# A change to a kernel

A Trainium2 kernel in raw Bass. Each change is traced through the code before it is run; then its result is given, and at the end why.

## The inputs

From the reference program:

~~~python
kernel_name = 'mk_hybrid_d1_jaxref_r8_e00b52'
~~~

The reference program's inputs, by name, type and shape:

~~~text
L0_attn_a_x: float32 [8, 512, 128]
L0_attn_a_w_qkv: float32 [3072, 128]
L0_attn_a_w_fproj: float32 [64, 32]
L0_attn_a_b_fproj: float32 [64]
L0_attn_a_w_out: float32 [128, 1024]
L0_attn_a_b_out: float32 [128]
L0_attn_b_wq: float32 [128, 128]
L0_attn_b_bq: float32 [128]
L0_attn_b_wk: float32 [128, 128]
L0_attn_b_bk: float32 [128]
L0_attn_b_wv: float32 [128, 128]
L0_attn_b_bv: float32 [128]
L0_attn_b_wo: float32 [128, 128]
L0_attn_b_bo: float32 [128]
L0_ffn_w1: float32 [512, 128]
L0_ffn_b1: float32 [512]
L0_ffn_w2: float32 [128, 512]
L0_ffn_b2: float32 [128]
~~~

## The kernel

This version passes the check below. Parts that the changes do not touch are left out, as marked.

~~~python
from contextlib import ExitStack
import numpy as np
import concourse.bass as bass
from concourse import mybir
F32 = mybir.dt.float32
F16 = mybir.dt.float16
ALU = mybir.AluOpType
ACT = mybir.ActivationFunctionType
AX = mybir.AxisListType
P = 128
BATCH, SEQ, DIM = 8, 512, 128
TOKENS = BATCH * SEQ
TILES = TOKENS // P
BLOCK = 512
TPB = BLOCK // P
BLOCKS = TOKENS // BLOCK
EPS = 1e-5
WSCALE = 64.0
A_HEADS, A_HEAD = 16, 64
A_INNER = A_HEADS * A_HEAD
A_PAIRS = A_HEADS // 2
# ... lines 22 to 24 left out
B_HEADS, B_HEAD, CHUNK = 16, 8, 128
CHUNKS = SEQ // CHUNK
B_GROUPS = B_HEADS // 4
B_SCALE = float(B_HEAD) ** -0.5
HIDDEN = 512
HT = HIDDEN // P
def at_least(eng, sem, value):
    if not isinstance(value, int) or value > 0:
        eng.wait_ge(sem, value)
# ... lines 34 to 36 left out
    def sb(self, name, shape, dt):
        return self.ctx.enter_context(self.nc.sbuf_tensor(f"{self.tag}_{name}", shape, dt))
    def ps(self, name, shape):
        return self.ctx.enter_context(self.nc.psum_tensor(f"{self.tag}_{name}", shape, F32))
    def sem(self, name):
        return self.ctx.enter_context(self.nc.semaphore(f"{self.tag}_{name}"))
class Norm:
    def __init__(self, s, ident, minus_half, bank):
        self.ident, self.minus_half, self.bank = ident, minus_half, bank
# ... lines 46 to 61 left out
        half, st = DIM // 2, self.stats
# ... lines 63 to 96 left out
def three_products(pe, out, stat_hi, stat_lo, mov_hi, mov_lo, first=True, last=True):
    pe.matmul(out, stat_hi, mov_hi, start=first, stop=False)
    pe.matmul(out, stat_hi, mov_lo, start=False, stop=False)
    return pe.matmul(out, stat_lo, mov_hi, start=False, stop=last)
def prepare(nc, d, x_all, ident, minus_half, wa, wf, wb):
    SLICE = 5 * A_INNER // BLOCKS
# ... lines 103 to 140 left out
        done = s.sem("done")
# ... lines 142 to 189 left out
            dve.tensor_reduce(wf["alpha1"][:], w1_raw[:], AX.X, ALU.add,
                              apply_absolute_value=True).then_inc(alpha1_sum, 1)
# ... lines 192 to 197 left out
            dve.tensor_scalar(wf["alpha1"][:], wf["alpha1"][:], 1.0 / DIM, None, ALU.mult).then_inc(done, 1)
# ... lines 199 to 253 left out
def attention_a(nc, x_all, ident, wa):
# ... lines 255 to 257 left out
    HQ = 2
    HEADCOLS = A_HEAD + 1
    Q_COPIES, K_COPIES = 8, 4
    with ExitStack() as ctx:
# ... lines 262 to 270 left out
        v_hi = s.sb("v_hi", [P, 2, TPB, 2, HEADCOLS], F16)
        v_lo = s.sb("v_lo", [P, 2, TPB, 2, A_HEAD], F16)
# ... lines 273 to 276 left out
        inv_sum = s.sb("inv_sum", [P, 2, HQ], F32)
        heads_out = s.sb("heads_out", [P, 2, TPB, P], F32)
# ... lines 279 to 282 left out
        pv = s.ps("pv", [P, 4, P])
        side = s.ps("side", [P, SEQ])
# ... lines 285 to 290 left out
        pv_ready = s.sem("pv_ready")
        inv_ready = s.sem("inv_ready")
        pv_taken = s.sem("pv_taken")
        side_ready = s.sem("side_ready")
# ... lines 295 to 335 left out
        def is_last(g, steps=1):
            return isinstance(g, int) and g >= STEPS - steps
        def is_first(g):
            return isinstance(g, int) and g == 0
# ... lines 340 to 375 left out
            def project_v(n):
                w = bass.ds(n % A_PAIRS * P, P)
                for t in range(TPB):
                    x = bass.ds(n // A_PAIRS * SEQ + t * P, P)
                    done = three_products(pe, side[:, t * P:(t + 1) * P], xt_hi[:, x], xt_lo[:, x],
                                          w_hi[:, V, w], w_lo[:, V, w])
                done.then_inc(side_ready, 1)
# ... lines 383 to 515 left out
            def value_full(n, count):
                act.wait_ge(side_ready, count + 1)
                at_least(act, v_split, n)
                act.activation(v_full[:], side[:], ACT.Copy, scale=1.0 / WSCALE).then_inc(v_copied, 1)
            def value_hi(n, par):
                act.wait_ge(v_copied, n + 1)
                at_least(act, pv_ready, 4 * n - 4)
                act.activation(v_hi[:, par, :, :, 0:A_HEAD], v_full[:].rearrange("p (t h c) -> p t h c", t=TPB, h=2),
                               ACT.Copy).then_inc(v_hi_ready, 1)
# ... lines 525 to 556 left out
        def _(pool):
# ... lines 558 to 568 left out
            def value_lo(n, par):
                pool.wait_ge(v_hi_ready, n + 1)
                pool.tensor_tensor(v_lo[:, par, :, :, :].rearrange("p t h c -> p (t h) c"),
                                   v_full[:].rearrange("p (a c) -> p a c", c=A_HEAD),
                                   v_hi[:, par, :, :, 0:A_HEAD].rearrange("p t h c -> p (t h) c"),
                                   ALU.subtract).then_inc(v_split, 1)
# ... lines 575 to 586 left out
            def ahead():
# ... lines 588 to 595 left out
        def _(dve):
# ... lines 597 to 605 left out
            def normalise(g, par, u):
                h, half = u // 2, u % 2
# ... lines 608 to 621 left out
            def add_out(p, count, before):
                dve.wait_ge(side_ready, count + 1)
                dve.wait_ge(side_taken, before)
                x4 = x_all[:, bass.ds(p // A_PAIRS * TPB, TPB), :].rearrange("p t c -> p (t c)")
# ... lines 626 to 652 left out
            def ahead():
# ... lines 654 to 664 left out
def feed_forward(nc, x_all, ident, minus_half, w, tag):
    with ExitStack() as ctx:
# ... lines 667 to 669 left out
        hidden = s.sb("hidden", [P, 2, HT, BLOCK], F32)
        hidden_hi = s.sb("hidden_hi", [P, 2, HT, BLOCK], F16)
        hidden_lo = s.sb("hidden_lo", [P, 2, HT, BLOCK], F16)
        scaled = s.sb("scaled", [P, TPB, DIM], F32)
        turn_bank = s.ps("turn_bank", [P, BLOCK])
        up = s.ps("up", [P, HT, BLOCK])
        down = s.ps("down", [P, TPB, DIM])
        norm = Norm(s, ident, minus_half, turn_bank)
        up_ready = s.sem("up_ready")
        gelu_ready = s.sem("gelu_ready")
        hidden_hi_ready = s.sem("hidden_hi_ready")
        hidden_split = s.sem("hidden_split")
        down_ready = s.sem("down_ready")
        down_free = s.sem("down_free")
        scaled_ready = s.sem("scaled_ready")
        summed = s.sem("summed")
        def x_block(n):
# ... lines 687 to 695 left out
        def has(n):
            return not isinstance(n, int) or n < BLOCKS
        block = ctx.enter_context(nc.Block())
        @block.tensor
        def _(pe):
            def expand(n, par):
                pe.wait_ge(norm.xt_ready, n + 1)
                for j in range(HT):
                    if not (isinstance(n, int) and n == 0):
                        pe.wait_ge(gelu_ready, HT * n - HT + j + 1)
                    hid = slice(j * P, (j + 1) * P)
                    pe.matmul(up[:, j, :], w["sign1"][:, hid], xt_hi[:, par, :], start=True, stop=False)
                    pe.matmul(up[:, j, :], w["sign1"][:, hid], xt_lo[:, par, :], start=False,
                              stop=True).then_inc(up_ready, 1)
            def contract(n, par):
                pe.wait_ge(hidden_split, HT * n + HT)
                pe.wait_ge(down_free, n + 1)
                for t in range(TPB):
                    tok = slice(t * P, (t + 1) * P)
                    for j in range(HT):
                        pe.matmul(down[:, t, :], hidden_hi[:, par, j, tok], w["sign2"][:, j, :], start=(j == 0),
                                  stop=False)
                        mm = pe.matmul(down[:, t, :], hidden_lo[:, par, j, tok], w["sign2"][:, j, :], start=False,
                                       stop=(j == HT - 1))
                mm.then_inc(down_ready, 1)
            def step(n, par):
                if has(n + 1):
                    expand(n + 1, 1 - par)
                if has(n + 2):
                    norm.pe_turn(pe, n + 2)
                contract(n, par)
            norm.pe_turn(pe, 0)
            expand(0, 0)
            norm.pe_turn(pe, 1)
            steps(pe, step)
        @block.scalar
        def _(act):
            def activate(n, par):
                at_least(act, down_free, n)
                for j in range(HT):
                    act.wait_ge(up_ready, HT * n + j + 1)
                    act.activation(hidden[:, par, j, :], up[:, j, :], ACT.Gelu, bias=w["b1"][:, j:j + 1],
                                   scale=w["alpha1"][:, j:j + 1]).then_inc(gelu_ready, 1)
                    act.wait_ge(gelu_ready, HT * n + j + 1)
                    act.activation(hidden_hi[:, par, j, :], hidden[:, par, j, :], ACT.Copy).then_inc(hidden_hi_ready, 1)
            def step(n, par):
                if has(n + 1):
                    activate(n + 1, 1 - par)
                if has(n + 2):
                    norm.act_hi(act, n + 2, xt_hi[:, par, :])
            norm.act_hi(act, 0, xt_hi[:, 0, :])
            norm.act_hi(act, 1, xt_hi[:, 1, :])
            activate(0, 0)
            steps(act, step)
        @block.gpsimd
        def _(pool):
            def split(n, par):
                for j in range(HT):
                    pool.wait_ge(hidden_hi_ready, HT * n + j + 1)
                    pool.tensor_tensor(hidden_lo[:, par, j, :], hidden[:, par, j, :], hidden_hi[:, par, j, :],
                                       ALU.subtract).then_inc(hidden_split, 1)
            def step(n, par):
                if has(n + 4):
                    norm.pool_rstd(pool, n + 4)
                if has(n + 1):
# ... lines 761 to 764 left out
            steps(pool, step)
        @block.vector
        def _(dve):
            def combine(n):
                x4 = x_block(n)
                dve.wait_ge(summed, n + 1)
                dve.wait_ge(down_ready, n + 1)
                dve.tensor_tensor(scaled[:], down[:], w["alpha2"][:].unsqueeze(1).to_broadcast([P, TPB, DIM]),
                                  ALU.mult).then_inc(down_free, 1)
                dve.tensor_tensor(x4, x4, w["b2"][:].unsqueeze(1).to_broadcast([P, TPB, DIM]),
                                  ALU.add).then_inc(scaled_ready, 1)
                dve.wait_ge(down_free, n + 2)
                dve.wait_ge(scaled_ready, n + 1)
                dve.tensor_tensor(x4, x4, scaled[:], ALU.add).then_inc(summed, 1)
            def lower(n, par):
                norm.dve_lo(dve, n, xt_hi[:, par, :], xt_lo[:, par, :])
            def step(n, par):
                if has(n + 2):
                    lower(n + 2, par)
                if has(n + 3):
                    norm.dve_apply(dve, n + 3, x_block(n + 3))
                if has(n + 4):
                    norm.dve_moments(dve, n + 4, x_block(n + 4))
                combine(n)
            dve.sem_inc(down_free, 1)
            dve.sem_inc(summed, 1)
            norm.dve_moments(dve, 0, x_block(0))
            for n in range(3):
                norm.dve_apply(dve, n, x_block(n))
                norm.dve_moments(dve, n + 1, x_block(n + 1))
                if n < 2:
                    lower(n, n)
            steps(dve, step)
def attention_b(nc, x_all, ident, minus_half, w):
    SEQS = BATCH
    UNITS = 2 * CHUNKS
# ... lines 801 to 808 stand in the diff
        xt_hi = s.sb("xt_hi", [P, SEQ], F16)
        xt_lo = s.sb("xt_lo", [P, SEQ], F16)
        xm = s.sb("xm", [P, CHUNKS], F32)
        xm_hi = s.sb("xm_hi", [P, CHUNKS], F16)
        xm_lo = s.sb("xm_lo", [P, CHUNKS], F16)
        full = s.sb("full", [P, B_GROUPS, SEQ], F32)
        lower = s.sb("lower", [P, B_GROUPS, SEQ], F16)
        q_stack = s.sb("q_stack", [P, 2, B_GROUPS, SEQ], F16)
        k_stack = s.sb("k_stack", [P, B_GROUPS, SEQ], F16)
        k_heads = s.sb("k_heads", [P, 2, B_GROUPS, 4, SEQ], F16)
        km_full = s.sb("km_full", [P, B_GROUPS, CHUNKS], F32)
# ... lines 820 to 823 left out
        v_hi = s.sb("v_hi", [P, 2, CHUNKS, B_HEADS, VC], F16)
        v_lo = s.sb("v_lo", [P, 2, CHUNKS, B_HEADS, B_HEAD], F16)
        vm_full = s.sb("vm_full", [INTER, DIM], F32)
# ... lines 827 to 832 left out
        inter_inv = s.sb("inter_inv", [P, INTER], F32)
        inter_probs = s.sb("inter_probs", [P, CHUNKS + 1, INTER], F32)
        at_hi = s.sb("at_hi", [INTER, SEQ], F16)
        at_lo = s.sb("at_lo", [INTER, SEQ], F16)
        inter_out = s.sb("inter_out", [P, 2, CHUNKS, DIM], F32)
        neg_max = s.sb("neg_max", [P, 2, UH], F32)
        probs = s.sb("probs", [P, 2, UH, CHUNK], F32)
# ... lines 840 to 854 stand in the diff
        scores_ready = s.sem("scores_ready")
        max_ready = s.sem("max_ready")
        exp_ready = s.sem("exp_ready")
# ... lines 858 to 860 left out
        pv_ready = s.sem("pv_ready")
        inv_ready = s.sem("inv_ready")
        intra_ready = s.sem("intra_ready")
        out_ready = s.sem("out_ready")
# ... lines 865 to 874 left out
        inter_steps = s.sem("inter_steps")
        inter_exp_ready = s.sem("inter_exp_ready")
        at_hi_ready = s.sem("at_hi_ready")
# ... lines 878 to 900 stand in the diff
            return isinstance(b, int) and b == SEQS - 1
        def is_first(b):
            return isinstance(b, int) and b == 0
        def run(eng, ahead, step, tail):
            ahead()
            step(0, 0)
            with eng.Fori(0, (SEQS - 4) // 2) as i:
# ... lines 908 to 920 left out
        def _(pe):
            def bank_free(n, item):
                _, by_dve, by_act = uses(n, item)
                at_least(pe, dve_took, by_dve)
                at_least(pe, act_took, by_act)
            def turn_x(n):
                bank_free(n, "xt")
                pe.wait_ge(norm.normed_ready, TPB * n + TPB)
                for t in range(TPB):
                    mm = pe.transpose(side[:, t * P:(t + 1) * P], norm.normed[:, t, :], ident[:])
                mm.then_inc(side_ready, 1)
            def project(name, g, n):
                bank_free(n, f"{name}{g}")
                rows = slice(g * P, (g + 1) * P)
# ... lines 935 to 947 stand in the diff
                    tok = slice(c * P, (c + 1) * P)
                    mm = three_products(pe, side[:, tok], xt_hi[:, tok], xt_lo[:, tok], w["v_hi"][:], w["v_lo"][:])
                mm.then_inc(side_ready, 1)
            def inter_scores(n, par):
                bank_free(n, "si")
                pe.wait_ge(stack_ready, 8 * n + 8)
                pe.wait_ge(km_steps, 6 * n + 6)
                for c in range(CHUNKS):
                    for g in range(B_GROUPS):
                        at = (c * B_GROUPS + g) * 16
                        mm = pe.matmul(side[:, at:at + 16], q_stack[:, par, g, c * P:(c + 1) * P],
# ... lines 959 to 972 stand in the diff
                pe.wait_ge(inter_steps, 5 * n + 5)
                for c in range(CHUNKS):
                    mm = pe.transpose(side[:, c * P:(c + 1) * P],
                                      inter_probs[:, c:c + 2, :].rearrange("p c i -> p (c i)"), ident[:])
                mm.then_inc(side_ready, 1)
            def inter_product(n):
                bank_free(n, "io")
                pe.wait_ge(vm_steps, 2 * n + 2)
                for c in range(CHUNKS):
                    tok = slice(c * P, (c + 1) * P)
                    mm = three_products(pe, side[:, tok], at_hi[:, tok], at_lo[:, tok], vm_hi[:], vm_lo[:])
# ... lines 984 to 990 stand in the diff
            def project_out(p):
                bank_free(p, "op")
                for c in range(CHUNKS):
                    tok = slice(c * P, (c + 1) * P)
                    mm = three_products(pe, side[:, tok], ot_hi[:, tok], ot_lo[:, tok], w["o_hi"][:], w["o_lo"][:])
                mm.then_inc(side_ready, 1)
            def score(b, par, u):
                c, half = u // 2, u % 2
# ... lines 999 to 1002 left out
                for j in range(2):
                    g = 2 * half + j
                    mm = pe.matmul(scores[:, u % 2, 4 * j:4 * j + 4, :], q_stack[:, par, g, c * P:(c + 1) * P],
                                   k_heads[:, par, g, :, c * P:(c + 1) * P], start=True, stop=True)
                mm.then_inc(scores_ready, 1)
            def turn(b, u):
                pe.wait_ge(exp_ready, UH * (UNITS * b + u + 1))
                at_least(pe, pt_split, UNITS * b + u)
                for h in range(UH):
                    mm = pe.transpose(pt[:, h, :], probs[:, u % 2, h, :], ident[:])
                mm.then_inc(pt_ready, 1)
            def values(b, par, u):
                c, half = u // 2, u % 2
                if u == 0:
                    pe.wait_ge(v_split, b + 1)
                pe.wait_ge(pt_split, UNITS * b + u + 1)
                at_least(pe, intra_ready, UNITS * b + u)
                for h in range(UH):
                    hh = UH * half + h
                    p_hi, p_lo = pt_hi[:, u % 2, h, :], pt_lo[:, u % 2, h, :]
                    pe.matmul(pv[:, h, 0:VC], p_hi, v_hi[:, par, c, hh, :], start=True, stop=False)
                    pe.matmul(pv[:, h, 0:B_HEAD], p_hi, v_lo[:, par, c, hh, :], start=False, stop=False)
                    mm = pe.matmul(pv[:, h, 0:VC], p_lo, v_hi[:, par, c, hh, :], start=False, stop=True)
                mm.then_inc(pv_ready, 1)
            def step(b, par):
                nxt = 1 - par
# ... lines 1029 to 1043 stand in the diff
                    if not (is_last(b) and u >= UNITS - 2):
                        score(b2, par if u < UNITS - 2 else nxt, u2)
                    if not is_last(b):
                        second_of[u]()
                    if u == 6 and not is_first(b):
                        turn_out(b - 1, nxt)
                    if u > 0:
# ... lines 1051 to 1058 stand in the diff
                    for g in range(B_GROUPS):
                        project(name, g, 0)
                key_means(0)
# ... lines 1062 to 1069 stand in the diff
                values(SEQS - 1, 1, UNITS - 1)
                turn_out(SEQS - 1, 1)
                project_out(SEQS - 1)
            run(pe, ahead, step, tail)
        @block.scalar
        def _(act):
            def x_hi(n):
                act.wait_ge(side_ready, all_of(n, "xt") + 1)
                act.activation(xt_hi[:], side[:], ACT.Copy).then_inc(norm.hi_ready, 1)
            def biased(name, g, n):
                i = g + (0 if name == "k" else B_GROUPS)
                act.wait_ge(side_ready, all_of(n, f"{name}{g}") + 1)
                at_least(act, stack_ready, 8 * n + i - 3)
                act.activation(full[:, g, :], side[:], ACT.Identity, bias=w[f"bias_{name}"][:, g:g + 1],
                               scale=(1.0 if name == "k" else B_SCALE) / WSCALE).then_inc(act_took, 1)
            def inter_exps(n):
                act.wait_ge(inter_steps, 5 * n + 2)
                act.activation(inter_exp[:], inter[:], ACT.Exp).then_inc(inter_exp_ready, 1)
            def inter_hi(n):
                act.wait_ge(side_ready, all_of(n, "at") + 1)
                act.activation(at_hi[:], side[0:INTER, :], ACT.Copy).then_inc(at_hi_ready, 1)
            def inter_copy(n, par):
                act.wait_ge(side_ready, all_of(n, "io") + 1)
                act.activation(inter_out[:, par, :, :].rearrange("p c f -> p (c f)"), side[:],
                               ACT.Copy).then_inc(act_took, 1)
# ... lines 1095 to 1097 left out
            def value_hi(n, par):
                act.wait_ge(dve_took, uses(n, "v")[1] + 1)
                at_least(act, pv_ready, UNITS * (n - 1))
                act.activation(v_hi[:, par, :, :, 0:B_HEAD],
                               v_full[:].rearrange("p c (h e) -> p c h e", h=B_HEADS),
                               ACT.Copy).then_inc(v_hi_ready, 1)
            def exps(b, u):
                act.wait_ge(max_ready, UNITS * b + u + 1)
                at_least(act, pt_ready, UNITS * b + u - 1)
                for h in range(UH):
                    act.activation(probs[:, u % 2, h, :], scores[:, u % 2, h, :], ACT.Exp,
                                   bias=neg_max[:, u % 2, h:h + 1]).then_inc(exp_ready, 1)
            def probs_hi(b, u):
                act.wait_ge(pt_ready, UNITS * b + u + 1)
                at_least(act, pv_ready, UNITS * b + u - 1)
                act.activation(pt_hi[:, u % 2, :, :], pt[:], ACT.Copy).then_inc(pt_hi_ready, 1)
            def step(b, par):
                nxt = 1 - par
                n = b + 1
                none = lambda: None
# ... lines 1118 to 1127 stand in the diff
                        exps(*unit_after(b, u, 1))
                    if not is_last(b):
# ... lines 1130 to 1137 stand in the diff
                for name in ("k", "q"):
                    for g in range(B_GROUPS):
# ... lines 1140 to 1147 stand in the diff
        def _(pool):
            def add_bias(n):
                pool.wait_ge(norm.normed_ready, TPB * n + TPB)
                x4 = x_block(n)
                pool.tensor_tensor(x4, x4, w["bias_o"][:].unsqueeze(1).to_broadcast([P, TPB, DIM]),
                                   ALU.add).then_inc(bias_added, 1)
            def stack_k(g, n):
                pool.wait_ge(k_lower_ready, B_GROUPS * n + g + 1)
                at_least(pool, k_heads_ready, 4 * n)
                pool.tensor_tensor(k_stack[:, g, :], full[:, g, :], lower[:, g, :], ALU.subtract).then_inc(stack_ready, 1)
            def stack_q(g, n, par):
                pool.wait_ge(act_took, uses(n, f"q{g}")[2] + 1)
                pool.tensor_tensor(lower[:, g, :], full[:, g, :], w["lower_rows"][:, 1:2].to_broadcast([P, SEQ]),
                                   ALU.mult).then_inc(q_lower_ready, 1)
                pool.wait_ge(q_lower_ready, B_GROUPS * n + g + 1)
# ... lines 1163 to 1175 left out
            def ahead():
# ... lines 1177 to 1185 left out
        def _(dve):
            def x_lo_and_sums(n):
                dve.wait_ge(norm.hi_ready, n + 1)
                dve.tensor_tensor(xt_lo[:], side[:], xt_hi[:], ALU.subtract).then_inc(norm.xt_ready, 1)
                dve.tensor_reduce(xm[:], side[:].rearrange("p (c t) -> p c t", c=CHUNKS), AX.X,
                                  ALU.add).then_inc(dve_took, 1)
            def x_means(n):
                dve.wait_ge(dve_took, uses(n, "xt")[1] + 1)
                dve.tensor_scalar(xm_hi[:], xm[:], 1.0 / CHUNK, None, ALU.mult).then_inc(xm_split, 1)
# ... lines 1195 to 1197 left out
            def lower_k(g, n):
                dve.wait_ge(act_took, uses(n, f"k{g}")[2] + 1)
                dve.tensor_scalar(lower[:, g, :], full[:, g, :], w["lower_rows"][:, 0:1], None,
                                  ALU.mult).then_inc(k_lower_ready, 1)
            def heads_of_k(n, par, heads):
                dve.wait_ge(stack_ready, 8 * n + B_GROUPS)
                if not is_first(n):
                    at_least(dve, scores_ready, UNITS * (n - 1))
                for r in heads:
# ... lines 1207 to 1219 stand in the diff
                dve.tensor_tensor(flat(km_stack), flat(km_full), flat(km_lower), ALU.subtract).then_inc(km_steps, 1)
                dve.wait_ge(km_steps, 6 * n + 2)
                for r in range(4):
                    dve.tensor_scalar(km_heads[:, :, r, :], km_stack[:], w["head_rows"][:, r:r + 1], None,
                                      ALU.mult).then_inc(km_steps, 1)
            def value_full(n):
                dve.wait_ge(side_ready, all_of(n, "v") + 1)
                if not is_first(n):
                    dve.wait_ge(v_split, n)
                dve.scalar_tensor_tensor(out=v_full[:], in0=side[:].rearrange("p (c f) -> p c f", c=CHUNKS),
                                         scalar=1.0 / WSCALE,
                                         in1=w["bias_v"][:].unsqueeze(1).to_broadcast([P, CHUNKS, DIM]),
                                         op0=ALU.mult, op1=ALU.add).then_inc(dve_took, 1)
            def value_lo(n, par):
                dve.wait_ge(v_hi_ready, n + 1)
                dve.tensor_tensor(v_lo[:, par, :, :, :].rearrange("p c h e -> p (c h) e"),
                                  v_full[:].rearrange("p c (h e) -> p (c h) e", h=B_HEADS),
                                  v_hi[:, par, :, :, 0:B_HEAD].rearrange("p c h e -> p (c h) e"),
                                  ALU.subtract).then_inc(v_split, 1)
            def inter_shift(n):
                dve.wait_ge(side_ready, all_of(n, "si") + 1)
                quads = lambda t: t[:].rearrange("p (i j) -> p i j", j=CHUNKS)
                if not is_first(n):
                    dve.wait_ge(inter_exp_ready, n)
                dve.tensor_tensor(inter[:], side[:, 0:CHUNKS * INTER], w["causal"][:], ALU.add).then_inc(dve_took, 1)
                dve.wait_ge(dve_took, uses(n, "si")[1] + 1)
                dve.tensor_reduce(inter_max[:], quads(inter), AX.X, ALU.max).then_inc(inter_steps, 1)
                dve.wait_ge(inter_steps, 5 * n + 1)
                dve.tensor_tensor(quads(inter), quads(inter),
                                  inter_max[:].unsqueeze(2).to_broadcast([P, INTER, CHUNKS]),
                                  ALU.subtract).then_inc(inter_steps, 1)
            def inter_normalise(n):
                quads = lambda t: t[:].rearrange("p (i j) -> p i j", j=CHUNKS)
                dve.wait_ge(inter_exp_ready, n + 1)
                dve.tensor_reduce(inter_sum[:], quads(inter_exp), AX.X, ALU.add).then_inc(inter_steps, 1)
                dve.wait_ge(inter_steps, 5 * n + 3)
                dve.reciprocal(inter_inv[:], inter_sum[:]).then_inc(inter_steps, 1)
                dve.wait_ge(inter_steps, 5 * n + 4)
                dve.tensor_tensor(inter_probs[:, 0:CHUNKS, :].rearrange("p c (i j) -> p (c i) j", j=CHUNKS), quads(inter_exp),
# ... lines 1259 to 1269 stand in the diff
            def inter_lo(n):
                dve.wait_ge(at_hi_ready, n + 1)
                dve.tensor_tensor(at_lo[:], side[0:INTER, :], at_hi[:], ALU.subtract).then_inc(dve_took, 1)
            def out_lo(p):
                dve.wait_ge(ot_hi_ready, p + 1)
                dve.tensor_tensor(ot_lo[:], side[:], ot_hi[:], ALU.subtract).then_inc(dve_took, 1)
            def add_out(p):
                dve.wait_ge(side_ready, all_of(p, "op") + 1)
                dve.wait_ge(bias_added, p + 1)
                x4 = x_block(p)
                dve.scalar_tensor_tensor(out=x4, in0=side[:].rearrange("p (t f) -> p t f", t=TPB),
                                         scalar=1.0 / WSCALE, in1=x4, op0=ALU.mult, op1=ALU.add).then_inc(dve_took, 1)
            def maxima(b, u):
                dve.wait_ge(scores_ready, UNITS * b + u + 1)
# ... lines 1284 to 1286 left out
            def probs_lo(b, u):
                dve.wait_ge(pt_hi_ready, UNITS * b + u + 1)
                dve.tensor_tensor(pt_lo[:, u % 2, :, :], pt[:], pt_hi[:, u % 2, :, :],
                                  ALU.subtract).then_inc(pt_split, 1)
            def normalise(b, par, u):
                c, half = u // 2, u % 2
# ... lines 1293 to 1321 stand in the diff
                        early[u]()
                    b2, u2 = unit_after(b, u, 2)
                    if not (is_last(b) and u >= UNITS - 2):
                        maxima(b2, u2)
                    if u == 7 and not is_first(b):
                        add_out(b - 1)
                    if not is_last(b):
                        late[u]()
                    if u > 0:
# ... lines 1331 to 1336 stand in the diff
                        if u == 4:
                            norm.dve_apply(dve, b + 2, x_block(b + 2))
            def ahead():
                dve.memset(v_hi[:], 1.0).then_inc(ones_set, 1)
                dve.memset(inter_probs[:, CHUNKS, :], 0.0).then_inc(ones_set, 1)
                norm.dve_moments(dve, 0, x_block(0))
                norm.dve_apply(dve, 0, x_block(0))
# ... lines 1344 to 1346 left out
                for g in range(B_GROUPS):
                    lower_k(g, 0)
                norm.dve_apply(dve, 1, x_block(1))
                heads_of_k(0, 0, range(4))
                means_of_k(0)
                value_full(0)
# ... lines 1353 to 1364 stand in the diff
def program(nc, d, out):
    with ExitStack() as ctx:
        s = Space(nc, ctx, "m")
# ... lines 1368 to 1370 left out
        INTER = B_HEADS * CHUNKS
        wf = {"sign1": s.sb("sign1", [P, HIDDEN], F16), "sign2": s.sb("sign2", [P, HT, DIM], F16),
              "alpha1": s.sb("alpha1", [P, HT], F32), "alpha2": s.sb("alpha2", [P, DIM], F32),
              "b1": s.sb("b1", [P, HT], F32), "b2": s.sb("b2", [P, DIM], F32)}
        wb = {"k_hi": s.sb("k_hi", [P, HIDDEN], F16), "k_lo": s.sb("k_lo", [P, HIDDEN], F16),
              "q_hi": s.sb("q_hi", [P, HIDDEN], F16), "q_lo": s.sb("q_lo", [P, HIDDEN], F16),
              "v_hi": s.sb("v_hi", [P, DIM], F16), "v_lo": s.sb("v_lo", [P, DIM], F16),
              "o_hi": s.sb("o_hi", [P, DIM], F16), "o_lo": s.sb("o_lo", [P, DIM], F16),
              "bias_k": s.sb("bias_k", [P, B_GROUPS], F32), "bias_q": s.sb("bias_q", [P, B_GROUPS], F32),
              "bias_v": s.sb("bias_v", [P, DIM], F32), "bias_o": s.sb("bias_o", [P, DIM], F32),
              "lower_rows": s.sb("lower_rows", [P, 2], F32), "head_rows": s.sb("head_rows", [P, 4], F32),
              "mean_select": s.sb("mean_select", [P, CHUNKS, INTER], F16),
              "causal": s.sb("causal", [P, CHUNKS * INTER], F32),
              "own_head": s.sb("own_head", [INTER, DIM], F32)}
# ... lines 1385 to 1402 left out
def layouts(a):
# ... lines 1404 to 1408 left out
    kinds = [wq, wq[:, order], wk, wk[:, order], wv]
# ... lines 1410 to 1464 left out
~~~

## The check

Each version is built for the chip and then run in the instruction-level simulator with its race detector on. The run must end, and the outputs must be finite and agree with the reference within bounds. A version can fail by a data race, a semaphore race, a deadlock, NaN or inf, wrong values, a read of memory that it has not written, or a refusal by the build. The simulator fills memory that was never written with NaN and refuses most reads of bytes that still belong to an earlier tile.

## Change 1, to the kernel above

~~~diff
--- before.py
+++ after.py
@@ -801,8 +801,9 @@
     UH = B_HEADS // 2
     VC = B_HEAD + 1
     INTER = B_HEADS * CHUNKS
-    SIDE = ("xt", "k0", "k1", "k2", "k3", "q0", "q1", "q2", "q3", "km", "v", "si", "vm", "ot", "op", "at", "io")
+    SIDE = ("xt", "k0", "k1", "k2", "k3", "q0", "q1", "q2", "q3", "v", "at", "si", "io", "ot", "op")
     ACT_TAKES = ("k0", "k1", "k2", "k3", "q0", "q1", "q2", "q3", "io")
+    OWN = ("at", "io")
     OUTPUT = ("ot", "op")
     with ExitStack() as ctx:
         s = Space(nc, ctx, "b")
@@ -840,15 +841,19 @@
         pt_hi = s.sb("pt_hi", [P, 2, UH, CHUNK], F16)
         pt_lo = s.sb("pt_lo", [P, 2, UH, CHUNK], F16)
         inv_sum = s.sb("inv_sum", [P, UH], F32)
-        intra_out = s.sb("intra_out", [P, UH, B_HEAD], F32)
         heads_out = s.sb("heads_out", [P, 2, CHUNKS, DIM], F32)
         ot_hi = s.sb("ot_hi", [P, SEQ], F16)
         ot_lo = s.sb("ot_lo", [P, SEQ], F16)
         scores = s.ps("scores", [P, 2, UH, CHUNK])
         pt = s.ps("pt", [P, UH, CHUNK])
-        pv = s.ps("pv", [P, UH, 64])
+        small = s.ps("small", [P, SEQ])
+        pv = small[:, 0:UH * VC].rearrange("p (h e) -> p h e", h=UH)
+        k_means = small[:, 128:128 + B_GROUPS * CHUNKS]
+        v_means = small[0:INTER, 256:256 + DIM]
         side = s.ps("side", [P, SEQ])
         norm = Norm(s, ident, minus_half, side)
+        means_ready = s.sem("means_ready")
+        means_taken = s.sem("means_taken")
         side_ready = s.sem("side_ready")
         dve_took = s.sem("dve_took")
         act_took = s.sem("act_took")
@@ -878,23 +883,16 @@
         ot_hi_ready = s.sem("ot_hi_ready")
         bias_added = s.sem("bias_added")
         ones_set = s.sem("ones_set")
-        def uses(n_or_b, item):
-            t = n_or_b + 1 if item in OUTPUT else n_or_b
-            short = [i for i in SIDE if i not in OUTPUT]
+        def uses(n, item):
             kinds = lambda items: (len(items), sum(i not in ACT_TAKES for i in items), sum(i in ACT_TAKES for i in items))
+            ahead = [i for i in SIDE if i not in OUTPUT + OWN]
+            first = [i for i in SIDE if i not in OUTPUT]
+            t = n + (2 if item in OUTPUT else 1 if item in OWN else 0)
             if not isinstance(t, int):
-                before, per = kinds(SIDE[:SIDE.index(item)]), kinds(SIDE)
-                ahead = kinds(short)
-                t_ = n_or_b + 2 if item in OUTPUT else n_or_b
-                return tuple(2 * a + p * (t_ - 2) + x for a, p, x in zip(ahead, per, before))
-            t_ = n_or_b + 2 if item in OUTPUT else n_or_b
-            if t_ < 2:
-                done = short * t_ + short[:short.index(item)]
-            elif t_ < SEQS:
-                done = short * 2 + list(SIDE) * (t_ - 2) + list(SIDE[:SIDE.index(item)])
-            else:
-                done = short * 2 + list(SIDE) * (SEQS - 2) + list(OUTPUT) * (t_ - SEQS) + list(OUTPUT[:OUTPUT.index(item)])
-            return kinds(done)
+                start, per = kinds(ahead + first + list(SIDE[:SIDE.index(item)])), kinds(SIDE)
+                return tuple(p * (t - 2) + x for p, x in zip(per, start))
+            parts = [ahead, first] + [list(SIDE)] * (SEQS - 2) + [[*OWN, *OUTPUT], list(OUTPUT)]
+            return kinds([i for part in parts[:t] for i in part] + parts[t][:parts[t].index(item)])
         def all_of(n_or_b, item):
             return uses(n_or_b, item)[0]
         def is_last(b):
@@ -935,13 +933,13 @@
                 three_products(pe, side[:], w[f"{name}_hi"][:, rows], w[f"{name}_lo"][:, rows], xt_hi[:],
                                xt_lo[:]).then_inc(side_ready, 1)
             def key_means(n):
-                bank_free(n, "km")
+                at_least(pe, means_taken, 2 * n)
                 pe.wait_ge(xm_split, 2 * n + 2)
                 for g in range(B_GROUPS):
                     rows = slice(g * P, (g + 1) * P)
-                    mm = three_products(pe, side[:, g * CHUNKS:(g + 1) * CHUNKS], w["k_hi"][:, rows],
+                    mm = three_products(pe, k_means[:, g * CHUNKS:(g + 1) * CHUNKS], w["k_hi"][:, rows],
                                         w["k_lo"][:, rows], xm_hi[:], xm_lo[:])
-                mm.then_inc(side_ready, 1)
+                mm.then_inc(means_ready, 1)
             def project_v(n):
                 bank_free(n, "v")
                 for c in range(CHUNKS):
@@ -959,14 +957,14 @@
                                        km_heads[:, g, :, :], start=True, stop=True)
                 mm.then_inc(side_ready, 1)
             def value_means(n, par):
-                bank_free(n, "vm")
+                pe.wait_ge(means_taken, 2 * n + 1)
                 pe.wait_ge(v_split, n + 1)
                 for c in range(CHUNKS):
-                    pe.matmul(side[0:INTER, 0:DIM], w["mean_select"][:, c, :], v_hi[:, par, c, :, 0:B_HEAD],
+                    pe.matmul(v_means, w["mean_select"][:, c, :], v_hi[:, par, c, :, 0:B_HEAD],
                               start=(c == 0), stop=False)
-                    mm = pe.matmul(side[0:INTER, 0:DIM], w["mean_select"][:, c, :], v_lo[:, par, c, :, :],
+                    mm = pe.matmul(v_means, w["mean_select"][:, c, :], v_lo[:, par, c, :, :],
                                    start=False, stop=(c == CHUNKS - 1))
-                mm.then_inc(side_ready, 1)
+                mm.then_inc(means_ready, 1)
             def turn_inter(n):
                 bank_free(n, "at")
                 pe.wait_ge(ones_set, 2)
@@ -984,7 +982,7 @@
                 mm.then_inc(side_ready, 1)
             def turn_out(p, par):
                 bank_free(p, "ot")
-                pe.wait_ge(out_ready, UNITS * p + UNITS)
+                pe.wait_ge(out_ready, p + 1)
                 for c in range(CHUNKS):
                     mm = pe.transpose(side[:, c * P:(c + 1) * P], heads_out[:, par, c, :], ident[:])
                 mm.then_inc(side_ready, 1)
@@ -1029,15 +1027,19 @@
                 none = lambda: None
                 first_of = (lambda: turn_x(b + 1), lambda: project("k", 1, b + 1), lambda: project("k", 3, b + 1),
                             lambda: project("q", 1, b + 1), lambda: project("q", 3, b + 1),
-                            lambda: project_v(b + 1), lambda: value_means(b + 1, nxt), none)
+                            none, none, none)
                 second_of = (lambda: project("k", 0, b + 1), lambda: project("k", 2, b + 1),
                              lambda: project("q", 0, b + 1), lambda: project("q", 2, b + 1),
-                             lambda: key_means(b + 1), lambda: inter_scores(b + 1, nxt), none,
-                             lambda: turn_inter(b + 1))
+                             lambda: project_v(b + 1), lambda: inter_scores(b + 1, nxt), none,
+                             lambda: value_means(b + 1, nxt))
                 for u in range(UNITS):
                     turn(b, u)
                     if not is_last(b):
                         first_of[u]()
+                    if u == 5:
+                        turn_inter(b)
+                    if u == 6:
+                        inter_product(b)
                     if u == 7 and not is_first(b):
                         project_out(b - 1)
                     b2, u2 = unit_after(b, u, 2)
@@ -1051,8 +1053,8 @@
                         values(b, par, u - 1)
                     elif not is_first(b):
                         values(b - 1, nxt, UNITS - 1)
-                if not is_last(b):
-                    inter_product(b + 1)
+                    if u == 3 and not is_last(b):
+                        key_means(b + 1)
             def ahead():
                 turn_x(0)
                 for name in ("k", "q"):
@@ -1062,8 +1064,6 @@
                 project_v(0)
                 inter_scores(0, 0)
                 value_means(0, 0)
-                turn_inter(0)
-                inter_product(0)
                 score(0, 0, 0)
                 score(0, 0, 1)
             def tail():
@@ -1118,10 +1118,14 @@
                 early = (lambda: x_hi(n), lambda: biased("k", 1, n), lambda: biased("k", 3, n),
                          lambda: biased("q", 1, n), lambda: biased("q", 3, n), none, none, none)
                 late = (lambda: biased("k", 0, n), lambda: biased("k", 2, n), lambda: biased("q", 0, n),
-                        lambda: biased("q", 2, n), none, lambda: value_hi(n, nxt), lambda: inter_exps(n),
-                        lambda: inter_hi(n))
+                        lambda: biased("q", 2, n), none, lambda: value_hi(n, nxt), none,
+                        lambda: inter_exps(n))
                 for u in range(UNITS):
                     probs_hi(b, u)
+                    if u == 5:
+                        inter_hi(b)
+                    if u == 6:
+                        inter_copy(b, par)
                     if not is_last(b):
                         early[u]()
                     if not (is_last(b) and u == UNITS - 1):
@@ -1130,8 +1134,6 @@
                         late[u]()
                     if u == 6 and not is_first(b):
                         out_hi(b - 1)
-                if not is_last(b):
-                    inter_copy(n, nxt)
             def ahead():
                 act.wait_ge(ones_set, 1)
                 x_hi(0)
@@ -1140,8 +1142,6 @@
                         biased(name, g, 0)
                 value_hi(0, 0)
                 inter_exps(0)
-                inter_hi(0)
-                inter_copy(0, 0)
                 exps(0, 0)
             run(act, ahead, step, lambda: out_hi(SEQS - 1))
         @block.gpsimd
@@ -1207,13 +1207,13 @@
                     dve.tensor_scalar(k_heads[:, par, :, r, :], k_stack[:], w["head_rows"][:, r:r + 1], None,
                                       ALU.mult).then_inc(k_heads_ready, 1)
             def means_of_k(n):
-                dve.wait_ge(side_ready, all_of(n, "km") + 1)
+                dve.wait_ge(means_ready, 2 * n + 1)
                 flat = lambda t: t[:].rearrange("p g c -> p (g c)")
-                dve.scalar_tensor_tensor(out=km_full[:], in0=side[:, 0:B_GROUPS * CHUNKS].rearrange(
+                dve.scalar_tensor_tensor(out=km_full[:], in0=k_means.rearrange(
                     "p (g c) -> p g c", g=B_GROUPS), scalar=1.0 / WSCALE,
                     in1=w["bias_k"][:].unsqueeze(2).to_broadcast([P, B_GROUPS, CHUNKS]), op0=ALU.mult,
-                    op1=ALU.add).then_inc(dve_took, 1)
-                dve.wait_ge(dve_took, uses(n, "km")[1] + 1)
+                    op1=ALU.add).then_inc(means_taken, 1)
+                dve.wait_ge(means_taken, 2 * n + 1)
                 dve.tensor_scalar(flat(km_lower), flat(km_full), w["lower_rows"][:, 0:1], None,
                                   ALU.mult).then_inc(km_steps, 1)
                 dve.wait_ge(km_steps, 6 * n + 1)
@@ -1259,11 +1259,11 @@
                                   inter_inv[:].unsqueeze(2).to_broadcast([P, INTER, CHUNKS]),
                                   ALU.mult).then_inc(inter_steps, 1)
             def means_of_v(n):
-                dve.wait_ge(side_ready, all_of(n, "vm") + 1)
+                dve.wait_ge(means_ready, 2 * n + 2)
                 if not is_first(n):
                     dve.wait_ge(act_took, uses(n - 1, "io")[2] + 1)
-                dve.tensor_tensor(vm_full[:], side[0:INTER, 0:DIM], w["own_head"][:], ALU.mult).then_inc(dve_took, 1)
-                dve.wait_ge(dve_took, uses(n, "vm")[1] + 1)
+                dve.tensor_tensor(vm_full[:], v_means, w["own_head"][:], ALU.mult).then_inc(means_taken, 1)
+                dve.wait_ge(means_taken, 2 * n + 2)
                 dve.tensor_copy(vm_hi[:], vm_full[:]).then_inc(vm_steps, 1)
                 dve.wait_ge(vm_steps, 2 * n + 1)
                 dve.tensor_tensor(vm_lo[:], vm_full[:], vm_hi[:], ALU.subtract).then_inc(vm_steps, 1)
@@ -1293,29 +1293,32 @@
                 dve.wait_ge(pv_ready, UNITS * b + u + 1)
                 dve.reciprocal(inv_sum[:], pv[:, :, B_HEAD]).then_inc(inv_ready, 1)
                 dve.wait_ge(inv_ready, UNITS * b + u + 1)
-                dve.tensor_tensor(intra_out[:], pv[:, :, 0:B_HEAD], inv_sum[:].unsqueeze(2).to_broadcast([P, UH, B_HEAD]),
+                cols = slice(half * UH * B_HEAD, (half + 1) * UH * B_HEAD)
+                dve.tensor_tensor(heads_out[:, par, c, cols].rearrange("p (h e) -> p h e", h=UH), pv[:, :, 0:B_HEAD],
+                                  inv_sum[:].unsqueeze(2).to_broadcast([P, UH, B_HEAD]),
                                   ALU.mult).then_inc(intra_ready, 1)
-                dve.wait_ge(intra_ready, UNITS * b + u + 1)
-                if u == 0:
-                    dve.wait_ge(act_took, uses(b, "io")[2] + 1)
-                cols = slice(half * UH * B_HEAD, (half + 1) * UH * B_HEAD)
-                dve.tensor_tensor(heads_out[:, par, c, cols], intra_out[:].rearrange("p h e -> p (h e)"),
-                                  inter_out[:, par, c, cols], ALU.add).then_inc(out_ready, 1)
+            def add_inter(p, par):
+                dve.wait_ge(intra_ready, UNITS * p + UNITS)
+                dve.wait_ge(act_took, uses(p, "io")[2] + 1)
+                dve.tensor_tensor(heads_out[:, par, :, :], heads_out[:, par, :, :], inter_out[:, par, :, :],
+                                  ALU.add).then_inc(out_ready, 1)
             def step(b, par):
                 nxt, n = 1 - par, b + 1
                 none = lambda: None
-                early = (none, lambda: lower_k(0, n), lambda: lower_k(2, n), none, none, lambda: value_full(n), none,
-                         none)
+                early = (none, lambda: lower_k(0, n), lambda: lower_k(2, n), none, none, none, none, none)
                 late = (none, lambda: lower_k(1, n), lambda: lower_k(3, n), lambda: heads_of_k(n, nxt, (0, 1, 2)),
                         lambda: (means_of_k(n), heads_of_k(n, nxt, (3,))),
-                        lambda: (value_lo(n, nxt), inter_shift(n)), lambda: means_of_v(n),
-                        lambda: (inter_normalise(n), inter_lo(n)))
+                        lambda: inter_shift(n), lambda: value_lo(n, nxt), lambda: means_of_v(n))
                 for u in range(UNITS):
                     if u == 7 and not is_first(b):
                         out_lo(b - 1)
                     if u == 0 and not is_last(b):
                         x_lo_and_sums(n)
+                    if u == 5 and not is_last(b):
+                        value_full(n)
                     probs_lo(b, u)
+                    if u == 5:
+                        inter_lo(b)
                     if u == 0 and not is_last(b):
                         x_means(n)
                     if not is_last(b):
@@ -1331,6 +1334,10 @@
                         normalise(b, par, u - 1)
                     elif not is_first(b):
                         normalise(b - 1, nxt, UNITS - 1)
+                    if u == 0:
+                        inter_normalise(b)
+                    if u == 1 and not is_first(b):
+                        add_inter(b - 1, nxt)
                     if not (isinstance(b, int) and b >= SEQS - 2):
                         if u == 1:
                             norm.dve_moments(dve, b + 2, x_block(b + 2))
@@ -1353,12 +1360,11 @@
                 value_lo(0, 0)
                 inter_shift(0)
                 means_of_v(0)
-                inter_normalise(0)
-                inter_lo(0)
                 maxima(0, 0)
                 maxima(0, 1)
             def tail():
                 normalise(SEQS - 1, 1, UNITS - 1)
+                add_inter(SEQS - 1, 1)
                 out_lo(SEQS - 1)
                 add_out(SEQS - 1)
             run(dve, ahead, step, tail)
~~~

### Trace

1. Hunks in order.
   - SIDE drops km and vm and reorders at/si/io; OWN is new.
   - `intra_out` goes. `pv` becomes columns 0:72 of `small`, `k_means` 128:144, `v_means` 256:384 on partitions 0:64. `means_ready` and `means_taken` are new.
   - `uses` is rewritten.
   - `key_means` and `value_means` move to `small`. `turn_out` waits for p + 1.
   - The PE, ACT and DVE step tables move at/io work into step b. `key_means(b + 1)` follows `values` at u == 3.
   - The `ahead` parts lose at/io for sequence 0.
   - `means_of_k` and `means_of_v` use the new semaphores.
   - `normalise` writes `heads_out` directly. `add_inter` adds `inter_out` once per sequence, and `tail` calls it.

2. Space. `scores` is 2*8*128*4 = 8192 bytes (4 banks), `pt` 4096 (2), `small` 2048 (1), `side` 2048 (1): eight banks. The largest `small` column is 383, below 512. Every slice is float32 and operand partitions start at 0. SBUF shrinks by `intra_out`.

3. Does `uses` follow the PE order? Part 0 is xt, k0-3, q0-3, v, si (11). Part 1 is those plus at and io (13). Parts 2 to 7 are SIDE (15), part 8 is at, io, ot, op, and part 9 is ot, op. PE step b issues xt,k0 | k1,k2 | k3,q0 | q1,q2 | q3,v | at(b),si | io(b),ot(b-1) | op(b-1), which is SIDE's order. For b = 0, at(0) has t = 1 and index 10 in part 1: 11 + 10 = 21 earlier uses. For b = 7, at(7) has t = 8. The symbolic trips b = 1..4 give t = 2..5 for at and for xt of b + 1, and `p * (t - 2) + x` starts from parts 0 and 1. The tail's ot(7) has t = 9. The counts agree.

4. Can the moved work deadlock? At u = 5, PE `turn_inter(b)` needs v taken, and DVE runs `value_full(n)` before `probs_lo(b, 5)`. ACT `inter_hi(b)` then lets DVE `inter_lo(b)` run, which frees si. `inter_shift(n)` is late[5], after `maxima(b, 7)`, whose score PE issues before `inter_scores`. At u = 6, io waits for si's take, ACT copies io, and ot follows. At u = 7, op waits for `out_lo(b - 1)`, which DVE issues first. `means_of_k(n)` at late[4] gets `means_ready` 2n+1 from PE at u = 3. `value_means` needs `v_split` n+1 from DVE late[6]. No cycle appears in the printed waits.

5. Are values read before they are made? `inter_normalise(0)` runs at step 0, u = 0, after `inter_exps(0)` in ACT's `ahead`. `turn_inter` waits for `inter_steps` 5b+5. `inter_product` waits for `vm_steps` 2b+2, and `means_of_v(b + 1)` cannot overwrite before act_took for io(b). `add_inter(b - 1)` waits for `intra_ready` 8b and for io's take. `turn_out` gets `out_ready` p+1, one increment per sequence.

6. The removed waits in `normalise` were on `intra_ready` and on io. Can the next reciprocal overwrite `inv_sum` while the multiply reads it? It waits for `pv_ready`, and the PE's `values` first did `at_least(pe, intra_ready, UNITS * b + u)`, so the earlier multiply has completed. For `heads_out[par]`, reuse two sequences later follows `out_lo(b - 2)`, which needed the transposes. For `inter_out[par]`, `inter_copy(b)` follows `vm_steps` 2b+2, produced after DVE's `add_inter(b - 2)` in queue order, at step b-1, u = 1. Those reuses are ordered.

7. Accumulation bits in `small`. A `start=True` matmul clears the written bits of the whole bank over the quadrants it writes. PE issues each head's three matmuls together, each g's three together, and all eight of `value_means` together. TensorE matmuls complete in program order, so no open group loses its bits. Cleared bits leave finished `pv` data readable.

8. The new question is the shared bank: can PE write `k_means` while DVE reads `pv`? At b = 0, u = 3, PE runs `values(0, 0, 2)`, which waits for `intra_ready` 2 and raises `pv_ready` to 3. Next is `key_means(1)` with `at_least(pe, means_taken, 2 * n)`, value 2, met in `ahead` by `means_of_v(0)`. Its other wait is `pe.wait_ge(xm_split, 2 * n + 2)`, value 4, met by DVE at u = 0. Neither waits for `intra_ready` 3. DVE at the end of its u = 3 runs `normalise(0, 0, 2)`: `dve.wait_ge(pv_ready, UNITS * b + u + 1)`, then a reciprocal and a multiply on `pv`. The PE writes at columns 128:144 are therefore unordered with the DVE reads at columns 0:72, same bank, all four quadrants. The Trainium skill's PSUM page says disjoint columns of one bank and quadrant still collide, with a hardware error and bad read data. Previously `key_means` wrote `side`, a different bank from `pv`.

9. Does the reverse direction have a guard? At u = 4, DVE `means_of_k(1)` reads `k_means`. PE `values(0, 0, 3)` waits for `pt_split` 4 and `intra_ready` 3, both produced in DVE's u = 3. It does not wait for `means_taken` 3, so PE may write `pv` during that read. This pair is open too.

10. For `value_means(1)` at u = 7, `v_split` 2 comes from late[6], issued before `normalise(0, 0, 5)` in the same DVE pass. For b = 0 no `project_out` adds a DVE wait. The omitted lines of `score` may add one, so this third pair is left undecided. The u = 3 pair has nothing omitted between `values` and `key_means`.

11. Weighing. Counters, buffer reuse and progress hold. By bytes nothing overlaps, since 0:72, 128:144 and 256:384 are disjoint, so a detector that compares only byte ranges would see no race. The check counts a PSUM bank conflict as a race, and steps 8 and 9 show unordered PE and DVE accesses to one bank in every step but the last. The earliest pair is `key_means(1)` against `normalise(0, 0, 2)`. The forecast is a data race on the bank of `small`; the remaining doubt is how strictly the detector applies bank granularity.

Verdict before the run: it fails with a data race (chance of passing: 40 in 100).

### Result

The version failed with a data race.

~~~text
PsumBankConflict: PSUM bank conflict (core 0): DVE READ(b_small) and the earlier PE WRITE(b_small) both use PSUM bank 6, partitions 0-31, and nothing orders them: the earlier instruction is PE instruction #12394 and engine DVE is only synchronized with PE instructions through #12382.
Prior Instruction I-4250 :  PE Matmult out=[dt.float32@b_small_set+140:[[512, 128], [1, 4]]] in=[dt.float16@b_xm_hi_set:[[4, 128], [1, 4]], dt.float16@m_k_lo_set+384:[[512, 128], [1, 128]]] start_tensor_calc=False stop_tensor_calc=True tile_size=(128, 128) tile_position=(0, 0)  update:S[b_means_ready]++1
Current Instruction I-8381 : DVE Reciprocal wait:S[b_pv_ready]>=3 out=[dt.float32@b_inv_sum_set:[[8, 128], [1, 8]]] in=[dt.float32@b_small_set+8:[[512, 128], [9, 8]]]  update:S[b_inv_ready]++1
~~~

## Trying a fix

Step 8 found it: the PE write at `b_small_set+140`, `k_means` of group 3, is `key_means(1)`, and the DVE Reciprocal waiting for `b_pv_ready` 3 is `normalise(0, 0, 2)`. Steps 9 and 10 name two sibling pairs; both directions are ordered here for both kinds of means.

~~~diff
--- before.py
+++ after.py
@@ -935,4 +935,5 @@
             def key_means(n):
                 at_least(pe, means_taken, 2 * n)
+                at_least(pe, intra_ready, UNITS * (n - 1) + 3)
                 pe.wait_ge(xm_split, 2 * n + 2)
                 for g in range(B_GROUPS):
@@ -959,4 +960,5 @@
             def value_means(n, par):
                 pe.wait_ge(means_taken, 2 * n + 1)
+                at_least(pe, intra_ready, UNITS * (n - 1) + 6)
                 pe.wait_ge(v_split, n + 1)
                 for c in range(CHUNKS):
@@ -1016,4 +1018,6 @@
                 pe.wait_ge(pt_split, UNITS * b + u + 1)
                 at_least(pe, intra_ready, UNITS * b + u)
+                if u in (3, 6) and not is_last(b):
+                    pe.wait_ge(means_taken, 2 * b + 2 + u // 3)
                 for h in range(UH):
                     hh = UH * half + h
~~~

Each means write now follows the multiply of unit 2 or 5, and `values` for units 3 and 6 follows `means_taken` 2b+3 or 2b+4. In DVE order those takes precede the matching `normalise`, and the scores that `maxima` needs are issued before PE stops, so no cycle appears. In `ahead` the new counts are negative and skipped. Remaining risks are a cycle through left-out waits, extra symbolic waits in the loop, and a fault hidden by the first. Chance of passing: 86 in 100.

The patched version passed the check.

The pass confirms that the conflict is gone and that no deadlock or second fault came out in this check; the patched version was not run on a chip. The patch cures the fault: PE waits for the real reads and takes in both directions. It gives up PE's freedom to run ahead at these points and keeps the shared bank. From b = 1 on, the new wait in `value_means` adds no order: `project_out(b - 1)`, issued before it, already waits through `bank_free` for `out_lo(b - 1)`, which DVE issues after `normalise` of unit 5. The run tested the waits together, so it proves none of them alone. The printed lines show no further place to mend.

## Why change 1 failed

The rule that decides the case comes from the message and from the Trainium skill's PSUM page: two engines may not access one bank and quadrant at the same time, even at disjoint columns. Before the change, `pv` was a PSUM tensor of its own and the means were written to `side`, so `bank_free` and the separate banks protected these lines.

A chip would be exposed too: the skill page reports a hardware error and wrong read data when such accesses overlap. Not run on a chip.

The trace in hindsight. Step 8 decided it. Recounted and holding: 11, 13 and 15 uses per part, 21 uses before at(0), eight banks, columns 0:72, 128:144 and 256:384.

The result settles step 11's doubt: between two engines in PSUM, the detector works by bank and quadrant, not by byte range. Step 9's pair is real by the code, though no run shows it; the patched version orders it with `means_taken` 2b+3. Step 10 was left open because lines of `score` are left out. No printed wait orders that pair at b = 0 before the patch, so the hazard is likely there, and the patched version closes it with the `intra_ready` wait for 8b+6. The source of `xm_split` 4 in step 8 rests partly on left-out lines.

To carry over. When separate PSUM tensors are packed into one bank, list every pair of accesses by two different engines, reads and writes alike, that share a quadrant of that bank, and find for each pair, in both directions, a semaphore wait or a chain of waits that orders them; disjoint columns do not make a pair safe.
